# A change to a kernel

A Trainium2 kernel in raw Bass. Each change is traced through the code before it is run; then its result is given, and at the end why.

## The inputs

From the reference program:

~~~python
kernel_name = 'mk_xattn_seq_d1_seqx_r4_994c63'
~~~

The reference program's inputs, by name, type and shape:

~~~text
x: float32 [4, 1024, 256]
ctx_1024: float32 [4, 154, 256]
L0_xattn_W_qkv: float32 [256, 768]
L0_xattn_W_self_out: float32 [256, 256]
L0_xattn_W_q: float32 [256, 256]
L0_xattn_W_kv: float32 [256, 512]
L0_xattn_W_cross_out: float32 [256, 256]
L0_xattn_W1: float32 [256, 1024]
L0_xattn_b1: float32 [1024]
L0_xattn_W2: float32 [1024, 256]
L0_xattn_b2: float32 [256]
L0_xattn_ln1_scale: float32 [256]
L0_xattn_ln1_bias: float32 [256]
L0_xattn_ln2_scale: float32 [256]
L0_xattn_ln2_bias: float32 [256]
L0_xattn_ln3_scale: float32 [256]
L0_xattn_ln3_bias: float32 [256]
~~~

## The kernel

This version passes the check below. Parts that the changes do not touch are left out, as marked.

~~~python
from contextlib import ExitStack
import concourse.bass as bass
from concourse import mybir
ALU = mybir.AluOpType
ACT = mybir.ActivationFunctionType
AX = mybir.AxisListType
F32 = mybir.dt.float32
BF16 = mybir.dt.bfloat16
F32R = mybir.dt.float32r
P = 128
EPS = 1e-6
MASKED = -1e30
# ... lines 13 to 16 left out
):
    B, L, D = x.shape
    LX = ctx_in.shape[1]
    F = w1.shape[1]
    H, DK = 16, 16
    SCALE = float(DK) ** -0.5
    KC = D // P
    FC = F // P
    HF = 512
    TT = HF // P
    NV = DK + 1
    KPX = LX // 2
    NPART = 2
    HALF = P // 2
    KROWS = HALF - NPART
# ... lines 32 to 48 left out
    with ExitStack() as ctx:
        def sb(name, shape, dt=F32):
            return ctx.enter_context(nc.sbuf_tensor(name, shape, dt))
        def sem(name):
            return ctx.enter_context(nc.semaphore(name))
        bank = ctx.enter_context(nc.psum_tensor("bank", [P, 8, HF], F32))
        wqkv_sb = sb("wqkv_sb", [P, KC, 3 * D])
        wso_sb = sb("wso_sb", [P, KC, D])
        wq_sb = sb("wq_sb", [P, KC, D])
        wkv_sb = sb("wkv_sb", [P, KC, 2 * D])
        wco_sb = sb("wco_sb", [P, KC, D])
        with ExitStack() as early:
            def sb_early(name, shape):
                return early.enter_context(nc.sbuf_tensor(name, shape, F32R))
# ... lines 63 to 71 left out
        ident = sb("ident", [P, P])
# ... lines 73 to 80 left out
        nx = nx_mem[:, 0:2 * TT * D].rearrange("p (h t d) -> p h t d", h=2, t=TT)
        nxT = sb("nxT", [P, 2, KC, HF])
        xn = sb("xn", [P, 2, TT, D])
        cT = vst_mem[:, 0:2 * KC * HF].rearrange("p (h k t) -> p h k t", h=2, k=KC)
        stats = sb("stats", [P, 2, TT, 6])
        mv = sb("mv", [P, 2, TT, 2])
        veps = sb("veps", [P, 2, TT])
        rstd = sb("rstd", [P, 2, TT])
# ... lines 89 to 96 left out
        with ExitStack() as room:
            def sb_room(name, shape, dt=F32):
                return room.enter_context(nc.sbuf_tensor(name, shape, dt))
            NPT = 16
# ... lines 101 to 150 left out
        A, C, E = Dense("A", False, 8), Dense("C", True, 4), Dense("E", True, 0)
        x1_stored = [sem(f"x1_stored{i}") for i in range(2)]
# ... lines 153 to 166 left out
        class Attention:
# ... lines 168 to 214 left out
            def tile_use(self, v, n):
                if isinstance(v, int) and v == 0:
                    return n
                return (self.MT + 1) * v + n - (n < self.M0)
            def turn_use(self, v):
                return (self.MT + 1) * (v + 1) - 1 + self.M0 * (v < 4 * B - 1)
        SA = Attention("S", True, L, L // P, q_parts, k_parts, v_aug, self_ctx, [0, 1, 2], [3], [(4, 5), (6, 7)],
# ... lines 222 to 224 left out
        XA = Attention("X", False, LX, 2, qx_parts, kx_parts, vx_aug, cross_ctx, [4, 0, 1], [5], [(2, 3), (6, 7)],
                       units_at=(0, 8, 9, 11, 15, 17), turn_at=4, weigh_at=(1, 0, 3, 2),
                       sums_at=(5, 1), invert_at=(5, 2), back_at=(6, 5), divide_at=(3, 1))
        EARLY_UNITS, EARLY_SLOTS, EARLY_FROM = 2, 12, 20
        n_slots = 6 * EARLY_SLOTS - EARLY_FROM
# ... lines 230 to 242 stand in the diff
        END_RING = {SA: 5, XA: 4}
        def score_bank(a, use):
            at = use - 4 * a.NS * (4 * B - 2)
            if at < 0:
                return a.s_banks[use % a.SB]
            x, y = a.m_banks[1]
            return [*(a.s_banks[(use - at + c) % a.SB] for c in range(a.SB)), y, x][at % END_RING[a]]
        def acc_bank(a, v, hf):
            return a.m_banks[1][0] if a is XA and v >= 4 * B - 2 and hf else a.acc[hf % a.AB]
        def acc_free_for(a, v, hf):
            n = 2 * v + hf
# ... lines 254 to 260 stand in the diff
        def order_heads(copy, dst, src, c, done):
            for k in range(KC):
                for j in range(2):
                    copy(ordered(dst, k, c, j), heads(src, k, c, j)).then_inc(done, 1)
# ... lines 265 to 267 left out
            return w[:, k, P * c:P * c + P].rearrange("p (a j g d) -> p j g d a", g=2, j=2, d=DK)[:, j]
        def keys_of(a, v):
# ... lines 270 to 277 stand in the diff
            eng.memset(k_st[w][:, :, :].rearrange("p i t -> p (i t)").bitcast(F32), 1.0).then_inc(filled, 1)
        def sequence(eng, a, slot):
# ... lines 280 to 283 left out
        def _(sp):
            def load_x(ph, src, b, hf):
                sp.dma_start(xt[:, hf], tokens(src, b, hf)).then_inc(ph.x_in[hf], 16)
            def load_ctx(b):
                sp.dma_start(cx[:, :, :], one(ctx_in, b).rearrange("b (k p) d -> p (b k) d", p=KPX)).then_inc(cx_in, 16)
            for s in range(8):
                sp.sem_inc(A.parts_stored[s], 16)
# ... lines 291 to 307 left out
            def store_a(b, more, ahead, then=None):
                for hf in range(2):
                    for s in range(4):
                        if then and s == 2:
                            then(hf)
                        dst = (q_parts, k_parts)[s // 2]
# ... lines 314 to 338 left out
            def load_stacks(a, v0, b, sides="qk"):
                w, u = v0 % 4, v0 // 2 + 2 * b
                for side, st, src in (("q", q_st, a.q_dram), ("k", k_st, a.k_dram)):
                    for r, part in enumerate(PARTS[side]) if side in sides else ():
                        rows = src[u, part].rearrange("(g r i) t -> g r i t", g=2, i=2)[w % 2]
                        if r < 2 or side == "q":
                            sp.dma_start(st[w][r:P:4, :, :].bitcast(F32), rows).then_inc(a.stack_in[w], 16)
                        else:
                            for j in range(2):
                                sp.dma_start(st[w][HALF * j + r:HALF * j + HALF - 4:4, :, :].bitcast(F32),
                                             rows[DK * j:DK * j + DK - 1]).then_inc(a.stack_in[w], 16)
                        if r == 2:
                            sp.dma_start(st[w][3:P:HALF, :, :].bitcast(F32), rows[DK - 1:2 * DK:DK]).then_inc(a.stack_in[w], 16)
            def load_values(a, v0, b):
# ... lines 353 to 357 left out
                else:
                    src = src.rearrange("b t (c e) -> t (b c) e", c=2)[:, c]
# ... lines 360 to 389 left out
            for s in range(8):
                sp.wait_ge(A.parts_stored[s], 16 + 16 * B)
# ... lines 392 to 395 left out
            def attention(a, then, ahead, behind=lambda w: None):
                def store(v0, b):
                    u = v0 // 2 + 2 * b
                    for hf in range(2):
                        sp.wait_ge(a.oC_ready[hf], 1 + u + 1)
                        sp.dma_start(one(a.out_dram, u).rearrange("u p t -> p (u t)")[:, HF * hf:HF * hf + HF],
                                     oC[:, hf]).then_inc(a.oC_stored[hf], 16)
                def window(v0, b):
                    v = v0 + 4 * b
                    if v0 + 3 < 4 * B and (v0 or a is SA):
                        if v0:
# ... lines 407 to 412 stand in the diff
                    if v0 + 3 < 4 * B and v0 % 2 == 0:
                        sp.wait_ge(a.pv_done, PROBS_STEPS + a.NS * v)
# ... lines 415 to 433 left out
            def load_dense(ph, src, cdram, b, hf):
                load_x(ph, src, b, hf)
                sp.dma_start(cT[:, hf], cdram[bass.ds(2 * b, 2)].rearrange("c p t -> p c t")[:, :, HF * hf:HF * hf + HF]
                             ).then_inc(ph.x_in[hf], 16)
# ... lines 438 to 446 left out
            def sums_c(b, hf, more):
                sp.wait_ge(C.xn_done, 2 + 2 * (2 * b + hf) + 2)
                sp.dma_start(tokens(x1_dram, b, hf), xn[:, hf]).then_inc(x1_stored[hf], 16)
                if more:
                    load_dense(C, x, self_ctx, b + 1, hf)
            def keys_x(v):
                sp.wait_ge(k_spare, v + 1)
                load_stacks(XA, v, 0, "k")
            def ahead_c():
                for v in range(2):
                    keys_x(v)
                sums_c(0, 0, True)
                keys_x(2)
                sums_c(0, 1, True)
            attention(SA, first_c, ahead_c)
            def products_c(b, hf):
# ... lines 463 to 498 stand in the diff
                        sp.wait_ge(XA.oC_stored[half], 16 + 16 * 2 * B)
                sp.dma_start(cT[:, hf], cross_ctx[bass.ds(2 * b, 2)].rearrange("c p t -> p c t")[:, :, HF * hf:HF * hf + HF]
# ... lines 501 to 506 stand in the diff
                if w in FIRST_E:
                    hf, part = divmod(FIRST_E.index(w), 2)
                    if part:
# ... lines 510 to 515 left out
            def store_e(b, left):
                for hf in range(2):
                    n = 2 * b + hf
                    if left > hf:
                        sp.wait_ge(E.xn_done, 2 + 2 * n + 4)
                        load_c(b + 1 + hf, 1 - hf)
                    for t0, t1 in ((0, TT),) if left or not hf else ((0, 2), (2, TT)):
                        sp.wait_ge(y_done, 2 + 2 * n + t1 // 2)
                        sp.dma_start(tokens(out, b, hf)[:, t0:t1],
                                     xn[:, hf, t0:t1]).then_inc(y_stored[hf], 16)
                    if left:
                        load_x(E, x1_dram, b + 1, hf)
            sp.wait_ge(E.xn_done, 2 + 2)
# ... lines 529 to 532 left out
            store_e(B - 1, 0)
            for hf in range(2):
# ... lines 535 to 545 stand in the diff
                    last = pe.matmul(dst, w[:, k, cols], src[:, k, :], start=(k == 0), stop=(k == KC - 1))
                return last
            def product(dst, terms, between=None):
                for j, (a_hi, a_lo, b_hi, b_lo) in enumerate(terms):
                    if between and j:
                        between(j - 1)
                    pe.matmul(dst, a_hi, b_lo, start=(j == 0), stop=False)
# ... lines 553 to 562 stand in the diff
                if v0 or n >= ring:
                    pe.wait_ge(a.m_free, use - ring + 1)
                for y, (i, qb) in enumerate(divmod(x, 8) for x in blocks):
                    masked = a.causal and k0 + keys == P * (qb + 1)
                    for j in range(2):
                        h0 = HALF * j
                        last = pe.matmul(banks[:, j, keys * y:keys * y + keys], q_st[w][h0:h0 + KROWS, i, P * qb:P * qb + P],
                                         keys_of(a, v0)[h0:h0 + KROWS, i, k0:k0 + keys], start=True, stop=not masked)
                    if masked:
                        end = keys * y + keys
                        for e0, width in ((HALF, P), (0, HALF)):
                            for j in range(2):
                                h0 = HALF * j
# ... lines 576 to 594 stand in the diff
                    pe.wait_ge(A.nxT_ready, KC * (2 * b + hf + 1) + i + 1)
                for t in range(2 * i, 2 * i + 2):
                    last = product(bank[:, i, D * (t % 2):D * (t % 2) + D],
# ... lines 598 to 601 left out
                last.then_inc(v_ready, 1)
                between(hf, 7 + 4 * i)
# ... lines 604 to 610 stand in the diff
                    pe.wait_ge(nxT_low_a, KC * n + KC)
                    for s in range(4):
# ... lines 613 to 616 left out
                        use, j = 10 * b + 4 * hf + s, 2 * s if s < 3 else 8
                        pe.wait_ge(A.lo_ready, 10 + use - 1)
                        product(bank[:, 2 + s % 2], [(wqk_hi[:, k, P * s:P * s + P], wqk_lo[:, k, P * s:P * s + P],
                                                      nxT_hi[:, hf, k, :], nxT_lo[:, hf, k, :]) for k in range(KC)],
                                lambda _, j=j: between(hf, j)).then_inc(A.p_ready, 1)
# ... lines 622 to 631 left out
                    if hf == 0:
                        pe.wait_ge(v_evac, 2 + 5 * b + 1)
                        pe.wait_ge(cx_in, 16 * b + 16)
                        for k in range(KC):
                            for kb in range(2):
                                last = pe.transpose(bank[:, 0, LX * k + KPX * kb:LX * k + KPX * kb + KPX],
# ... lines 638 to 647 left out
                for kb in range(2):
                    ks = slice(KPX * kb, KPX * kb + KPX)
                    last = product(bank[0:KPX, 0, D * kb:D * kb + D],
                                   [(cxT_hi[:, k, ks], cxT_lo[:, k, ks], wvx_hi[:, k, :], wvx_lo[:, k, :]) for k in range(KC)])
                last.then_inc(v_ready, 1)
# ... lines 653 to 658 left out
            def attention(a, ahead):
                pe.sem_inc(a.pv_done, PROBS_STEPS)
                def scores(v0, b, s, i):
                    v, w = v0 + 4 * b, v0 % 4
                    hf, kb, lo, n = a.steps[s]
                    use = 4 * (a.NS * v0 + s) + i
                    if s == 0 and i == 0:
# ... lines 666 to 672 stand in the diff
                        pe.wait_ge(a.m_free, (a.MT + 1) * 4 * B)
                    rows = slice(HALF * (i % 2), HALF * (i % 2) + HALF)
                    pe.matmul(bank[:, score_bank(a, use), 0:n], keys_of(a, v0)[rows, i // 2, P * kb:P * kb + P],
                              q_st[w][rows, i // 2, lo:lo + n], start=True, stop=True).then_inc(a.st_ready, 1)
                def weigh(v0, b, s):
# ... lines 678 to 681 left out
                    if kb == 0:
                        pe.wait_ge(a.acc_free, acc_free_for(a, v, hf))
                        if a is XA and v == 4 * B - 2 and hf:
                            pe.wait_ge(a.m_free, (a.MT + 1) * 4 * B)
                    if s in a.diag:
                        pe.wait_ge(a.mask_done, a.ND * v + 2 * a.diag.index(s) + 2)
                    else:
                        pe.wait_ge(a.exp_done, a.SB + 4 * (a.NS * v + s) + 4)
                    for i in range(4):
                        pt = (4 * (a.NS * v0 + s) + i) % NPT
                        col = 8 * NV * kb + NV * (2 * i + w % 2)
                        last = pe.matmul(bank[32 * i:32 * i + 32, acc_bank(a, v0, hf), lo - HF * hf:lo - HF * hf + n],
                                         v_cur[w // 2][:, col:col + 32],
                                         probs[:, pt, 0:n], start=(kb == 0), stop=(s == a.last[hf]))
                    last.then_inc(a.pv_done, 1)
                def slot(q, b):
                    v0, s = q // a.NS, q % a.NS
                    for i in range(5):
# ... lines 700 to 724 stand in the diff
            def ahead_c(step):
# ... lines 726 to 732 stand in the diff
                for hf in range(2):
# ... lines 734 to 742 stand in the diff
                            project_c(b + 1, hf, i)
                        between(i)
                    pe.wait_ge(C.nxT_ready, 2 * n + 2)
                    for c in range(2):
                        pe.wait_ge(C.lo_ready, 2 + 2 * n + c - 1)
                        project(bank[:, c], wqx_sb, slice(P * c, P * c + P), nxT[:, hf]).then_inc(C.p_ready, 1)
# ... lines 749 to 757 stand in the diff
                pe.wait_ge(c_lo, KC * n + KC)
                pe.wait_ge(E.xn_done, 2 + 2 * n + i - 1)
                for t in range(2 * i, 2 * i + 2):
                    last = product(bank[:, o_bank + i, D * (t % 2):D * (t % 2) + D],
                                   [(cT_hi[:, hf, k, P * t:P * t + P], cT_lo[:, hf, k, P * t:P * t + P], wco_hi[:, k, :],
                                     wco_lo[:, k, :]) for k in range(KC)])
                last.then_inc(E.o_ready, 1)
            def ahead_e(step):
                if step == 0:
                    pe.wait_ge(XA.m_free, (XA.MT + 1) * 4 * B - 1)
# ... lines 768 to 783 left out
            def dense_e(b, more):
                for hf in range(2):
                    n = 2 * b + hf
                    ahead = hf == 0 or more
# ... lines 788 to 797 left out
                    for i in range(2):
                        pe.wait_ge(y_done, 2 + 2 * n + i - 1)
                        for t in range(2 * i, 2 * i + 2):
                            if t == 0:
                                part_in(0)
                            last = product(bank[:, 6 + i, D * (t % 2):D * (t % 2) + D],
# ... lines 804 to 813 left out
        def _(act):
# ... lines 815 to 818 left out
            def scaled(ph, i, n, hf, b0):
                for k in range(KC):
                    act.wait_ge(ph.tp_ready, 2 * n + k + 1)
                    act.activation(nxT[:, hf, k, :], bank[:, b0 + k, :], ACT.Identity, bias=lnb_sb[:, i, k:k + 1],
                                   scale=lns_sb[:, i, k:k + 1]).then_inc(ph.nxT_ready, 1)
            def high(ph, use, dst, src):
                act.wait_ge(ph.p_ready, use + 1)
                act.copy(dst, src).then_inc(ph.hi_ready, 1)
# ... lines 827 to 835 left out
            def dense_a(b, more):
# ... lines 837 to 861 left out
                for kb in range(2):
                    last = act.copy(vstx[:, kb, :, 0:DK], bank[0:KPX, 0, D * kb:D * kb + D].rearrange("p (h d) -> p h d", d=DK))
# ... lines 864 to 878 left out
            for k in range(KC):
                act.copy(wvx_hi[:, k, :], wkv_sb[:, k, D:2 * D]).then_inc(w_high_a, 1)
# ... lines 881 to 883 left out
            def attention(a, ahead):
                def slot(q, b):
                    v0, s = q // a.NS, q % a.NS
                    if v0 >= 4 * B:
                        return
                    v = v0 + 4 * b
                    n = a.steps[s][3]
                    step = a.NS * v + s
                    act.wait_ge(a.pv_done, step + 1)
                    if a is SA and q < PROBS_STEPS:
# ... lines 894 to 913 stand in the diff
                    for c in range(2):
                        act.wait_ge(C.parts_stored[2 * hf + c], 16 * b + 16)
                        high(C, 2 * n + c, parts_c[:, hf, c, 0, :], bank[:, c, :])
            def context_high(b, hf, k):
                act.wait_ge(c_in[hf], 16 * b + 16)
                act.copy(cT_hi[:, hf, k], cT[:, hf, k]).then_inc(c_hi, 1)
            def scaled_e(n, hf):
                scaled(E, 2, n, hf, 2)
# ... lines 922 to 928 stand in the diff
                    for f in range(FC + 1):
                        if f < FC:
                            act.wait_ge(h_ready, FC * n + f + 1)
                            act.wait_ge(h_lo, FC * n + f + 1)
                            act.activation(hT[:, f % HRING, :], bank[:, 1 - f % 2, :], ACT.Relu, bias=b1_sb[:, f:f + 1]).then_inc(h_evac, 1)
# ... lines 934 to 944 left out
        def _(dve):
# ... lines 946 to 962 left out
            def bn_stats(src, hf, ts):
                for t in ts:
                    last = dve.bn_stats(stats[:, hf, t, :], src[:, hf, t, :])
                return last
            def moments(ph, src, n, hf, ts=range(TT)):
                if src is xn:
                    dve.wait_ge(ph.xn_done, 2 + 2 * n + 2)
                bn_stats(src, hf, ts).then_inc(ph.stat_done, 1)
                dve.wait_ge(ph.stat_done, n + 1)
                dve.sem_inc(ph.stat_seen, 1)
# ... lines 973 to 991 stand in the diff
                                  ).then_inc(a.m_free, 1)
# ... lines 993 to 1001 stand in the diff
                dve.tensor_scalar(nm[:, par, 0, :], bank[0:32, m, 0:P], -1.0, None, ALU.mult).then_inc(a.nm_hi, 1)
# ... lines 1003 to 1013 stand in the diff
            def tokens_low(n, hf, k):
                dve.wait_ge(nxT_high_a, KC * n + k + 1)
                dve.tensor_tensor(nxT_lo[:, hf, k, :], nxT[:, hf, k, :], nxT_hi[:, hf, k, :].bitcast(F32),
                                  ALU.subtract).then_inc(nxT_low_a, 1)
# ... lines 1018 to 1024 stand in the diff
                        moments_a(b + 1, hf)
                    for s in range(4):
                        j = 2 * s if s < 3 else 8
                        between(hf, j)
                        low(A, 10 * b + 4 * hf + s, parts[:, hf, s], bank[:, 2 + s % 2, :])
# ... lines 1030 to 1070 left out
            def attention(a, ahead):
                def turn_sums(v0, b, hf):
                    v = v0 + 4 * b
                    dve.wait_ge(a.oN_done, 2 + 2 * v + hf - 1)
                    dve.wait_ge(a.pv_done, PROBS_STEPS + a.NS * v + a.last[hf] + 1)
                    dve.transpose(oT[:, hf].rearrange("p c d -> p (c d)"), bank[:, acc_bank(a, v0, hf), :]).then_inc(a.acc_free, 1)
# ... lines 1077 to 1080 left out
                def turn_back(v0, b, hf):
                    v, u = v0 + 4 * b, v0 // 2 + 2 * b
                    dve.wait_ge(a.oN_done, 2 + 2 * v + hf + 1)
                    dve.wait_ge(a.oC_stored[hf], 16 * u + 16)
# ... lines 1085 to 1092 stand in the diff
                                turn_sums(v1, 0, hf)
                        for hf in range(2):
                            v1 = v0 - hf
                            if n == a.invert_at[hf] and v1 >= 0:
                                invert(v1, 0, hf)
                        for hf in range(2):
                            v1 = v0 - hf
# ... lines 1100 to 1110 stand in the diff
                            turn_sums(v1, 0, hf)
                            invert(v1, 0, hf)
                        v1, s1 = divmod(q - TAIL, a.NS)
                        if 4 * B - 2 - hf <= v1 and v1 % 2 and s1 == a.last[hf]:
                            turn_back(v1, 0, hf)
                    ahead(q - (4 * B - 2) * a.NS)
# ... lines 1117 to 1120 left out
            def residual(ph, b, hf, i, o_bank, per):
                n = 2 * b + hf
                dve.wait_ge(ph.x_in[hf], per * b + per)
                dve.wait_ge(ph.o_ready, 2 * n + i + 1)
                dve.tensor_tensor(xn[:, hf, 2 * i:2 * i + 2, :], xt[:, hf, 2 * i:2 * i + 2, :],
                                  bank[:, o_bank + i, :].rearrange("p (t d) -> p t d", t=2), ALU.add).then_inc(ph.xn_done, 1)
            def sums_c(b, hf):
                dve.wait_ge(x1_stored[hf], 16 * b + 16)
                for i in range(2):
                    residual(C, b, hf, i, 4, 32)
                moments(C, xn, 2 * b + hf, hf)
            def ahead_c(step):
                if step in (9, 17):
                    sums_c(0, step // 16)
                if step == 15:
                    dve.wait_ge(SA.pv_done, PROBS_STEPS + (4 * B - 2) * SA.NS)
                    normalize(C, xn, 0, 0)
            attention(SA, ahead_c)
            def dense_c(b, more):
                for hf in range(2):
# ... lines 1141 to 1147 stand in the diff
                    if more:
                        sums_c(b + 1, hf)
                    between(1)
                    for c in range(2):
# ... lines 1152 to 1160 stand in the diff
            def scaled_low(n, hf):
                for k in range(KC):
                    dve.wait_ge(nxT_high, 2 * n + k + 1)
                    dve.tensor_tensor(nT_lo[:, hf, k, :], nxT[:, hf, k, :], nT_hi[:, hf, k, :].bitcast(F32),
                                      ALU.subtract).then_inc(nxT_low, 1)
            def sums_e(b, hf, i, o_bank=4):
                dve.wait_ge(y_stored[hf], 16 * b + 16)
                residual(E, b, hf, i, o_bank, 16)
            def ahead_e(step):
                if step == 0:
                    dve.wait_ge(w_ffn, 16 * 2)
                    dve.wait_ge(XA.st_ready, 4 * XA.NS * (4 * B - 2))
# ... lines 1173 to 1195 left out
            def dense_e(b, more):
                for hf in range(2):
                    n = 2 * b + hf
                    ahead = hf == 0 or more
# ... lines 1200 to 1224 left out
        def _(pool):
# ... lines 1226 to 1243 left out
            def deviation(ph, n, hf):
                pool.wait_ge(ph.var_ready, n + 1)
                pool.tensor_tensor(veps[:, hf, :], mv[:, hf, :, 1], eps_sb[:, :], ALU.add).then_inc(ph.eps_done, 1)
                pool.wait_ge(ph.eps_done, n + 1)
                pool.tensor_tensor(rstd[:, hf, :], veps[:, hf, :], minus_half[:, :], ALU.pow).then_inc(ph.rstd_ready, 1)
# ... lines 1249 to 1287 left out
            def attention(a, ahead):
                def mask(v0, b, s):
                    for p in range(2):
                        use = 4 * (a.NS * v0 + s) + 2 * p
                        pool.wait_ge(a.exp_done, a.SB + use + 2 + 4 * b * 4 * a.NS)
                        pool.sem_inc(a.exp_seen, 1)
                        tri = probs[:, use % NPT:use % NPT + 2, 0:P]
                        pool.affine_select(out=tri, in_=tri, compare_op=ALU.is_ge, fill=0.0, base=0,
                                           pattern=[[0, 2], [1, P]], channel_multiplier=-1).then_inc(a.mask_done, 1)
                def divide(v0, b, hf):
                    v, g, u = v0 + 4 * b, v0 % 2, v0 // 2 + 2 * b
                    if not g:
                        pool.wait_ge(a.oC_ready[hf], 1 + u)
                    pool.wait_ge(a.rs_done, 2 * v + hf + 1)
                    pool.tensor_tensor(oN[:, hf, :, DK * g:DK * g + DK], oT[:, hf, :, 0:DK],
                                       rs[:, hf, :].unsqueeze(2).to_broadcast([P, 16, DK]), ALU.mult).then_inc(a.oN_done, 1)
                def slot(q, b):
                    v0, s = q // a.NS, q % a.NS
                    for hf in range(2):
                        v1 = v0 - hf
                        if s == a.divide_at[hf] and 0 <= v1 < 4 * B:
                            divide(v1, b, hf)
                    if v0 < 4 * B and s in a.diag:
                        mask(v0, b, s)
                    ahead(q - (4 * B - 2) * a.NS)
                sequence(pool, a, slot)
# ... lines 1314 to 1317 left out
            def ahead_c(step):
# ... lines 1319 to 1329 left out
                if step in (11, 19):
                    deviation(C, step // 16, step // 16)
            attention(SA, ahead_c)
            spare_keys(3)
            def dense_c(b, more):
                for hf in range(2):
# ... lines 1336 to 1345 stand in the diff
                pool.wait_ge(E.nx_ready, n + 1)
                pool.tensor_tensor(xt[:, hf], xn[:, hf], b2_sb[:, :].unsqueeze(1).to_broadcast([P, TT, D]),
                                   ALU.add).then_inc(xb_ready, 1)
            def ahead_e(step):
                if step in (-3, -2, -1, 0):
                    hf, k = divmod(step + 3, KC)
                    pool.wait_ge(c_in[hf], 16)
                    pool.wait_ge(XA.st_ready, 4 * XA.NS * (4 * B - 3))
# ... lines 1354 to 1359 stand in the diff
                    pool.wait_ge(w_ffn, 16 * 2)
                    pool.wait_ge(XA.st_ready, 4 * XA.NS * 4 * B)
                    pool.wait_ge(w_high, 1)
                    pool.tensor_copy(w2_hi, w2_sb[:, :, :]).then_inc(w_high, 1)
            attention(XA, ahead_e)
# ... lines 1365 to 1394 left out
~~~

## The check

Each version is built for the chip and then run in the instruction-level simulator with its race detector on. The run must end, and the outputs must be finite and agree with the reference within bounds. A version can fail by a data race, a semaphore race, a deadlock, NaN or inf, wrong values, a read of memory that it has not written, or a refusal by the build. The simulator fills memory that was never written with NaN and refuses most reads of bytes that still belong to an earlier tile.

## Change 1, to the kernel above

~~~diff
--- before.py
+++ after.py
@@ -230,13 +230,21 @@
         early_slots = [[]] * EARLY_FROM + [
             [(x // SA.MT, x % SA.MT) for x in range(2 * SA.MT * i // n_slots, 2 * SA.MT * (i + 1) // n_slots)]
             for i in range(n_slots)]
-        EARLY_X = {3: (3,), 4: (1, 3), 5: (1, 3), 6: (0, 1, 2, 3), 7: (0, 1, 2)}
-        LATE_X = 6
+        NC, HALF_STEPS = 2 * B - 2, 16
+        EARLY_X = {3: (3,), 4: (0, 1, 2, 3, 3), 5: (0, 1, 1, 2, 3, 3)}
+        LATE_X = 4
         places_x = [(n, j) for n in EARLY_X for j in EARLY_X[n]]
-        early_x = {place: divmod(x, XA.MT) for x, place in enumerate(places_x)}
-        assert len(places_x) == 2 * XA.MT and LATE_X == 2 * B - 2
-        def ring_x(n):
-            return 1 if n < LATE_X else 2
+        early_x = {place: [divmod(x, XA.MT) for x, p in enumerate(places_x) if p == place] for place in places_x}
+        assert len(places_x) == 2 * XA.MT and LATE_X == NC - 2
+        RING_X = (sum(n < LATE_X for n, _ in places_x), 2 * XA.MT + 1, (XA.MT + 1) * (2 * HALF_STEPS // XA.NS + 2) - XA.M0)
+        assert RING_X[0] % 2 and RING_X[2] % 2
+        def ring_of(a, use):
+            return 1 if a is XA and (use < RING_X[0] or RING_X[1] <= use < RING_X[2]) else 2
+        nx_late = partsx[:, :, :, :].bitcast(F32).rearrange("p c s t -> p (c s t)").rearrange("p (t d) -> p t d", t=TT)
+        parts_late = [w[:, :, :].bitcast(F32R).rearrange("p k n -> p (k n)")[:, 0:NPART * HF].rearrange("p (s t) -> p s t", s=NPART)
+                      for w in (wqkv_sb, wkv_sb)]
+        def late_part(n, c):
+            return parts_late[c] if n >= NC else parts_c[:, n % 2, c]
         def tokens_bank(n):
             return 6 if n < LATE_X else 4
         PROJECT_AT = (1, 2)
@@ -254,7 +262,7 @@
             return 2 + n - a.AB + 1 - (a is XA and n > 2 * (4 * B - 2))
         def score_free(a, use):
             at = use - 4 * a.NS * (4 * B - 2)
-            return a.SB + use + 1 - (a.SB if at < a.SB else 4 if at < 5 else END_RING[a])
+            return a.SB + use + 1 - (a.SB if at < a.SB else min(at + 1, END_RING[a]))
         LAG = 2
         TAIL = LAG + 1
         PROBS_STEPS = NPT // 4
@@ -270,8 +278,8 @@
             width = a.nkb * P
             at = 0 if a.causal else width * (v // 4)
             return k_st[v % 4][:, :, at:at + width]
-        def unit_banks(a, use, ring):
-            x, y = a.m_banks[use % ring]
+        def unit_banks(a, use):
+            x, y = a.m_banks[use % ring_of(a, use)]
             return bank[:, x:y + 1, :]
         def fill_stacks(eng, w, filled):
             eng.memset(q_st[w][:, :, :].rearrange("p i t -> p (i t)").bitcast(F32), 0.0).then_inc(filled, 1)
@@ -407,6 +415,9 @@
                             sp.wait_ge(a.st_ready, 4 * a.NS * v)
                         else:
                             sp.wait_ge(st_filled, 6)
+                        if a is XA and (v0 + 3) % 4 == 0:
+                            for s in range(4):
+                                sp.wait_ge(C.parts_stored[s], 16 + 16 * ((v0 + 3) // 4 + 1))
                         load_stacks(a, v0 + 3, b, "qk" if a.causal else "q")
                     if v0 + 1 < 4 * B:
                         rows(a, v0 + 1, b)
@@ -463,36 +474,30 @@
                 for c in range(2):
                     sp.wait_ge(C.lo_ready, 2 + 2 * (2 * b + hf) + c + 1)
                     sp.dma_start(one(qx_parts, 2 * b + c).rearrange("u s p t -> p (u s) t")[:, :, HF * hf:HF * hf + HF],
-                                 parts_c[:, hf, c].bitcast(F32)).then_inc(C.parts_stored[2 * hf + c], 16)
+                                 late_part(2 * b + hf, c).bitcast(F32)).then_inc(C.parts_stored[2 * hf + c], 16)
             for hf in range(2):
                 sums_c(1, hf, True)
                 products_c(0, hf)
             for hf in range(2):
                 sp.wait_ge(SA.oC_stored[hf], 16 + 16 * 2 * B)
-            sums_c(2, 0, True)
+            sums_c(2, 0, False)
             for s in range(4):
                 sp.wait_ge(C.parts_stored[s], 16 + 16)
             load_stacks(XA, 0, 0, "q")
             products_c(1, 0)
-            sums_c(2, 1, True)
+            sums_c(2, 1, False)
             products_c(1, 1)
             load_stacks(XA, 1, 0, "q")
             for hf in range(2):
-                sums_c(3, hf, False)
-                products_c(2, hf)
-                if hf:
-                    keys_x(3)
-                    load_stacks(XA, 2, 0, "q")
-            products_c(3, 0)
+                load_dense(C, x, self_ctx, 3, hf)
+            products_c(2, 0)
+            keys_x(3)
+            load_stacks(XA, 2, 0, "q")
             rows(XA, 0, 0)
-            products_c(3, 1)
             sp.wait_ge(v_spare, 2)
             load_values(XA, 1, 0)
+            products_c(2, 1)
             load_stacks(XA, 3, 0, "q")
-            for s in range(4):
-                sp.wait_ge(C.parts_stored[s], 16 + 16 * B)
-            for s in range(2):
-                sp.wait_ge(x1_stored[s], 16 + 16 * B)
             def load_c(b, hf):
                 if b == B - 1:
                     for half in range(2):
@@ -501,6 +506,15 @@
                              ).then_inc(c_in[hf], 16)
             FIRST_E = (5, 7, 9, 11)
             def first_e(w):
+                hf, part = divmod(w, HALF_STEPS // XA.NS)
+                if hf < 2 and part == 2:
+                    sums_c(B - 1, hf, False)
+                if 0 < hf < 3 and part == 0:
+                    products_c(B - 1, hf - 1)
+                if w in (FIRST_E[0], FIRST_E[2]):
+                    half = FIRST_E.index(w) // 2
+                    sp.wait_ge(C.xn_done, 2 + 2 * (NC + half) + 2)
+                    sp.wait_ge(x1_stored[half], 16 + 16 * B)
                 if w == FIRST_E[1]:
                     for half in range(2):
                         sp.wait_ge(XA.oC_stored[half], 16 + 16 * 2)
@@ -535,11 +549,12 @@
                 sp.wait_ge(y_stored[hf], 16 + 16 * B + 16 * hf)
         @block.tensor
         def _(pe):
-            def transposes(ph, n, hf, b0):
+            def transposes(ph, n, hf, b0, src=None):
                 pe.wait_ge(ph.nx_ready, n + 1)
+                src = nx[:, hf] if src is None else src
                 for k in range(KC):
                     for t in range(TT):
-                        last = pe.transpose(bank[:, b0 + k, P * t:P * t + P], nx[:, hf, t, P * k:P * k + P], ident[:, :])
+                        last = pe.transpose(bank[:, b0 + k, P * t:P * t + P], src[:, t, P * k:P * k + P], ident[:, :])
                     last.then_inc(ph.tp_ready, 1)
             def project(dst, w, cols, src):
                 for k in range(KC):
@@ -553,10 +568,11 @@
                     pe.matmul(dst, a_lo, b_hi, start=False, stop=False)
                     last = pe.matmul(dst, a_hi, b_hi, start=False, stop=(j == len(terms) - 1))
                 return last
-            def max_tile(a, v0, b, n, ring):
+            def max_tile(a, v0, b, n):
                 v, w = v0 + 4 * b, v0 % 4
                 blocks, k0, keys, _ = a.tiles[n]
-                use, banks = a.tile_use(v, n), unit_banks(a, a.tile_use(v0, n), ring)
+                use, banks = a.tile_use(v, n), unit_banks(a, a.tile_use(v0, n))
+                ring = ring_of(a, use)
                 if n == 0:
                     n_q, n_k = TRANSFERS["q"], TRANSFERS["k"]
                     pe.wait_ge(a.stack_in[w], 16 * (n_q * (v0 // 4 + 1) + n_k * (v0 // 4 + 1 if a.causal else 1)))
@@ -576,19 +592,20 @@
                                 last = pe.matmul(banks[:, j, end - width:end], eye[h0:h0 + HALF, e0:e0 + P],
                                                  below[h0:h0 + HALF, 0:width], start=False, stop=width == HALF)
                 last.then_inc(a.m_ready, 1)
-            def turn(a, v0, b, ring):
+            def turn(a, v0, b):
                 v, par = v0 + 4 * b, v0 % 2
-                use, m = a.turn_use(v0) + 4 * b * (a.MT + 1), a.m_banks[a.turn_use(v0) % ring][0]
+                use = a.turn_use(v0) + 4 * b * (a.MT + 1)
+                ring, m = ring_of(a, use), a.m_banks[use % ring_of(a, use)][0]
                 if a.causal:
                     pe.wait_ge(a.mxc_ready, v + 1)
                 pe.wait_ge(a.m_free, use - (min(a.M0, ring - 1) if v0 < 4 * B - 1 else 0))
                 src = mxc[:, par] if a.causal else mx[:, par, 0]
                 pe.transpose(bank[0:32, m, 0:P], src, ident[:, :]).then_inc(a.m_ready, 1)
-            def first_tiles(a, tiles, ring):
+            def first_tiles(a, tiles):
                 for v, n in tiles:
                     if v == 1 and n == a.M0:
-                        turn(a, 0, 0, ring)
-                    max_tile(a, v, 0, n, ring)
+                        turn(a, 0, 0)
+                    max_tile(a, v, 0, n)
             pe.wait_ge(consts_ok, 1)
             def values_a(b, hf, i, ahead, between):
                 if ahead:
@@ -604,7 +621,7 @@
             def dense_a(b, more, early=None):
                 def between(hf, j):
                     if early:
-                        first_tiles(SA, early[EARLY_SLOTS * hf + j], EARLY_UNITS)
+                        first_tiles(SA, early[EARLY_SLOTS * hf + j])
                 for hf in range(2):
                     n = 2 * b + hf
                     ahead = hf == 0 or more
@@ -666,7 +683,7 @@
                         pe.wait_ge(a.rows_in[v0 % 2], 4 * 16 * (v0 // 2 + 2 * b + 1))
                     pe.wait_ge(a.exp_done, score_free(a, use))
                     if a is XA and use in (1, 2):
-                        pe.wait_ge(C.lo_ready, 2 * 2 * B + use)
+                        pe.wait_ge(C.lo_ready, 2 * NC + use)
                     if use == 4 * a.NS * (4 * B - 2) + a.SB:
                         pe.wait_ge(a.m_free, (a.MT + 1) * 4 * B - 1)
                     if a is SA and use == 4 * a.NS * (4 * B - 2) + 4:
@@ -700,25 +717,26 @@
                         if i == (a.weigh_at[s] if v0 < 4 * B - 2 else 4) and 0 <= q - LAG < 4 * B * a.NS:
                             weigh((q - LAG) // a.NS, b, (q - LAG) % a.NS)
                         if 5 * s + i == a.turn_at and v0 + 1 < 4 * B:
-                            turn(a, v0 + 1, b, a.MB)
+                            turn(a, v0 + 1, b)
                         for n in range(a.MT):
                             if a.units_at[n] == 5 * s + i and v0 + 2 < 4 * B:
-                                max_tile(a, v0 + 2, b, n, a.MB)
+                                max_tile(a, v0 + 2, b, n)
                         if i < 4 and v0 < 4 * B:
                             scores(v0, b, s, i)
-                    if v0 >= 4 * B - 2:
-                        ahead(q - (4 * B - 2) * a.NS)
+                    ahead(q - (4 * B - 2) * a.NS)
+                    if a is XA:
+                        late_c(*divmod(q, HALF_STEPS))
                 sequence(pe, a, slot)
             pe.wait_ge(v_evac, 2 + 5 * B)
             pe.wait_ge(A.lo_ready, 10 + 10 * B)
-            def project_c(b, hf, i, ts=range(2)):
+            def project_c(b, hf, i, ts=range(2), o_bank=4):
                 n = 2 * b + hf
                 if 0 in ts:
                     pe.wait_ge(C.x_in[hf], 32 * b + 32)
                     pe.wait_ge(C.xn_done, 2 + 2 * n + i - 1)
                 for t in ts:
                     for k in range(KC):
-                        last = pe.matmul(bank[:, 4 + i, D * t:D * t + D], cT[:, hf, k, P * (2 * i + t):P * (2 * i + t) + P],
+                        last = pe.matmul(bank[:, o_bank + i, D * t:D * t + D], cT[:, hf, k, P * (2 * i + t):P * (2 * i + t) + P],
                                          wso_sb[:, k, :], start=(k == 0), stop=(k == KC - 1))
                 if 1 in ts:
                     last.then_inc(C.o_ready, 1)
@@ -726,7 +744,7 @@
                 if step == 1:
                     pe.wait_ge(SA.m_free, (SA.MT + 1) * 4 * B)
                     pe.wait_ge(w_late, 16 * 4)
-                if step % 2 and step < 16:
+                if step % 2 and 0 < step < 16:
                     project_c(0, step // 8, step // 4 % 2, (step // 2 % 2,))
             attention(SA, ahead_c)
             def dense_c(b, more):
@@ -734,9 +752,9 @@
                     n = 2 * b + hf
                     def between(j):
                         if (n, j) in early_x:
-                            first_tiles(XA, [early_x[n, j]], ring_x(n))
+                            first_tiles(XA, early_x[n, j])
                     if n == LATE_X:
-                        pe.wait_ge(C.xn_done, 2 + 2 * 2 * B)
+                        pe.wait_ge(C.xn_done, 2 + 2 * NC)
                     transposes(C, n, hf, tokens_bank(n))
                     for i in range(2):
                         if more:
@@ -749,9 +767,25 @@
                         between(2 + c)
             pe.wait_ge(SA.exp_done, SA.SB + 4 * 4 * B * SA.NS)
             pe.wait_ge(w_ordered, 2 * 2 * KC)
-            for b in range(B - 1):
+            for b in range(B - 2):
                 dense_c(b, True)
-            dense_c(B - 1, False)
+            dense_c(B - 2, False)
+            def late_c(hf, r):
+                n = NC + hf
+                if hf > 1:
+                    return
+                if r in (1, 2):
+                    if hf:
+                        pe.wait_ge(C.lo_ready, 2 + 2 * (n - 1) + r)
+                    elif r == 1:
+                        pe.wait_ge(XA.m_free, RING_X[1])
+                    project_c(B - 1, hf, r - 1, o_bank=6)
+                if r == 10:
+                    transposes(C, n, hf, 6, nx_late)
+                if r in (13, 14):
+                    c = r - 13
+                    pe.wait_ge(C.nxT_ready, 2 * n + 2)
+                    project(bank[:, 6 + c], wqx_sb, slice(P * c, P * c + P), nxT[:, hf]).then_inc(C.p_ready, 1)
             pe.wait_ge(SA.acc_free, 2 + 2 * 4 * B)
             def project_e(b, hf, i, o_bank=4):
                 n = 2 * b + hf
@@ -894,20 +928,20 @@
                         for part in range(2):
                             act.wait_ge(A.parts_stored[2 * q + part], 16 + 16 * B)
                     if a is XA and q == 2:
-                        act.wait_ge(C.lo_ready, 2 + 2 * 2 * B)
+                        act.wait_ge(C.lo_ready, 2 + 2 * NC)
                     if a is XA and q in (2, 3):
                         for c in range(2):
-                            act.wait_ge(C.parts_stored[2 * (q - 2) + c], 16 + 16 * B)
+                            act.wait_ge(C.parts_stored[2 * (q - 2) + c], 16 + 16 * (B - 1))
                     for i in range(4):
                         act.wait_ge(a.st_ready, 4 * step + i + 1)
                         use = 4 * (a.NS * v0 + s) + i
                         act.activation(probs[:, use % NPT, 0:n], bank[:, score_bank(a, use), 0:n], ACT.Exp,
                                        scale=SCALE).then_inc(a.exp_done, 1)
-                    ahead(q - (4 * B - 2) * a.NS)
+                    ahead(*divmod(q, HALF_STEPS))
                 sequence(act, a, slot)
             act.wait_ge(A.lo_ready, 10 + 10 * B)
-            attention(SA, lambda step: None)
-            for b in range(B):
+            attention(SA, lambda hf, r: None)
+            for b in range(B - 1):
                 for hf in range(2):
                     n = 2 * b + hf
                     scaled(C, 1, n, hf, tokens_bank(n))
@@ -922,7 +956,18 @@
                 for k in range(KC):
                     act.wait_ge(E.nxT_ready, 2 * n + k + 1)
                     act.copy(nT_hi[:, hf, k, :], nxT[:, hf, k, :]).then_inc(nxT_high, 1)
-            attention(XA, lambda step: None)
+            def late_c(hf, r):
+                n = NC + hf
+                if hf > 1:
+                    return
+                if r == 11:
+                    scaled(C, 1, n, hf, 6)
+                if r in (14, 15):
+                    c = r - 14
+                    if hf:
+                        act.wait_ge(C.parts_stored[c], 16 + 16 * B)
+                    high(C, 2 * n + c, late_part(n, c)[:, 0, :], bank[:, 6 + c, :])
+            attention(XA, late_c)
             def dense_e(b, more):
                 for hf in range(2):
                     n = 2 * b + hf
@@ -973,19 +1018,20 @@
                 for t in range(TT):
                     last = dve.bn_aggr(mv[:, hf, t, :], stats[:, hf, t, :])
                 last.then_inc(ph.var_ready, 1)
-            def normalize(ph, src, n, hf):
+            def normalize(ph, src, n, hf, dst=None):
                 dve.wait_ge(ph.rstd_ready, n + 1)
+                dst = nx[:, hf] if dst is None else dst
                 for t in range(TT):
-                    last = dve.tensor_scalar(nx[:, hf, t, :], src[:, hf, t, :], mv[:, hf, t, 0:1], rstd[:, hf, t:t + 1],
+                    last = dve.tensor_scalar(dst[:, t, :], src[:, hf, t, :], mv[:, hf, t, 0:1], rstd[:, hf, t:t + 1],
                                              ALU.subtract, ALU.mult)
                 last.then_inc(ph.nx_ready, 1)
             def low(ph, use, part, src):
                 dve.wait_ge(ph.hi_ready, use + 1)
                 dve.tensor_tensor(part[:, 1, :], src, part[:, 0, :].bitcast(F32), ALU.subtract).then_inc(ph.lo_ready, 1)
-            def max_tile(a, v0, b, n, ring):
+            def max_tile(a, v0, b, n):
                 v, par = v0 + 4 * b, v0 % 2
                 blocks, _, keys, part = a.tiles[n]
-                use, banks = a.tile_use(v, n), unit_banks(a, a.tile_use(v0, n), ring)
+                use, banks = a.tile_use(v, n), unit_banks(a, a.tile_use(v0, n))
                 dve.wait_ge(a.m_ready, use + 1)
                 dve.tensor_reduce(mx[:, par, part].rearrange("p (j y) -> p j y", j=2)[:, :, blocks.start:blocks[-1] + 1:blocks.step],
                                   banks[:, :, 0:len(blocks) * keys].rearrange("p j (y k) -> p j y k", k=keys), AX.X, ALU.max
@@ -993,9 +1039,10 @@
                 if a.causal and n == a.MT - 1:
                     dve.wait_ge(a.m_free, use + 1)
                     dve.tensor_tensor(mxc[:, par], mx[:, par, 0], mx[:, par, 1], ALU.max).then_inc(a.mxc_ready, 1)
-            def negate(a, v0, b, ring):
+            def negate(a, v0, b):
                 v, par = v0 + 4 * b, v0 % 2
-                use, m = a.turn_use(v0) + 4 * b * (a.MT + 1), a.m_banks[a.turn_use(v0) % ring][0]
+                use = a.turn_use(v0) + 4 * b * (a.MT + 1)
+                m = a.m_banks[use % ring_of(a, use)][0]
                 if v0 >= 2:
                     dve.wait_ge(a.rows_in[par], 4 * 16 * (v0 // 2 + 2 * b))
                 dve.wait_ge(a.m_ready, use + 1)
@@ -1003,11 +1050,11 @@
                 dve.wait_ge(a.nm_hi, v + 1)
                 dve.scalar_tensor_tensor(nm[:, par, 1, :], bank[0:32, m, 0:P], -1.0, nm[:, par, 0, :].bitcast(F32),
                                          ALU.mult, ALU.subtract).then_inc(a.m_free, 1)
-            def first_tiles(a, tiles, ring):
+            def first_tiles(a, tiles):
                 for v, n in tiles:
                     if v == 1 and n == a.M0:
-                        negate(a, 0, 0, ring)
-                    max_tile(a, v, 0, n, ring)
+                        negate(a, 0, 0)
+                    max_tile(a, v, 0, n)
             def moments_a(b, hf):
                 dve.wait_ge(A.x_in[hf], 16 * b + 16)
                 moments(A, xt, 2 * b + hf, hf)
@@ -1018,7 +1065,7 @@
             def dense_a(b, more, early=None):
                 def between(hf, j):
                     if early:
-                        first_tiles(SA, early[EARLY_SLOTS * hf + j], EARLY_UNITS)
+                        first_tiles(SA, early[EARLY_SLOTS * hf + j])
                 for hf in range(2):
                     n = 2 * b + hf
                     if more:
@@ -1085,8 +1132,10 @@
                     dve.transpose(oC[:, hf, :], oN[:, hf].rearrange("p c d -> p (c d)")).then_inc(a.oC_ready[hf], 1)
                 def window(v0):
                     for n in range(a.MT + 1):
+                        if a is XA:
+                            late_c(*divmod(v0, HALF_STEPS // a.NS), n)
                         if n == a.M0:
-                            negate(a, v0 + 1, 0, a.MB)
+                            negate(a, v0 + 1, 0)
                         for hf in range(2):
                             v1 = v0 - hf
                             if n == a.sums_at[hf] and v1 >= 0:
@@ -1100,11 +1149,11 @@
                             if n == a.back_at[hf] and v1 >= 0 and v1 % 2:
                                 turn_back(v1, 0, hf)
                         if n < a.MT:
-                            max_tile(a, v0 + 2, 0, n, a.MB)
+                            max_tile(a, v0 + 2, 0, n)
                 def slot(q):
                     v0, s = q // a.NS, q % a.NS
                     if v0 + 1 < 4 * B and s == a.turn_at // 5:
-                        negate(a, v0 + 1, 0, a.MB)
+                        negate(a, v0 + 1, 0)
                     for hf in range(2):
                         v1, s1 = divmod(q - LAG, a.NS)
                         if 4 * B - 2 - hf <= v1 < 4 * B and s1 == a.last[hf]:
@@ -1141,7 +1190,7 @@
                     n = 2 * b + hf
                     def between(j):
                         if (n, j) in early_x:
-                            first_tiles(XA, [early_x[n, j]], ring_x(n))
+                            first_tiles(XA, early_x[n, j])
                     if hf == 0 or more:
                         normalize(C, xn, n + 1, 1 - hf)
                     between(0)
@@ -1152,9 +1201,27 @@
                         low(C, 2 * n + c, parts_c[:, hf, c], bank[:, c, :])
                         between(2 + c)
             dve.wait_ge(SA.pv_done, PROBS_STEPS + 4 * B * SA.NS)
-            for b in range(B - 1):
+            for b in range(B - 2):
                 dense_c(b, True)
-            dense_c(B - 1, False)
+            dense_c(B - 2, False)
+            def late_c(hf, w, n):
+                x = NC + hf
+                if w == 0 and n == 0 and 0 < hf < 3:
+                    low(C, 2 * (x - 1) + 1, late_part(x - 1, 1), bank[:, 7, :])
+                if hf > 1:
+                    return
+                if w == 1 and n in (0, 2):
+                    if n == 0:
+                        dve.wait_ge(x1_stored[hf], 16 * (B - 1) + 16)
+                    residual(C, B - 1, hf, n // 2, 6, 32)
+                if w == 1 and n == 3:
+                    moments(C, xn, x, hf)
+                if w == 2 and n == 1:
+                    if hf:
+                        dve.wait_ge(C.tp_ready, KC * x)
+                    normalize(C, xn, x, hf, nx_late)
+                if w == 3 and n == XA.MT:
+                    low(C, 2 * x, late_part(x, 0), bank[:, 6, :])
             def context_low(n, hf, k):
                 dve.wait_ge(c_hi, KC * n + k + 1)
                 dve.tensor_tensor(cT_lo[:, hf, k], cT[:, hf, k], cT_hi[:, hf, k].bitcast(F32), ALU.subtract).then_inc(c_lo, 1)
@@ -1336,10 +1403,9 @@
                     n = 2 * b + hf
                     if more:
                         deviation(C, n + 2, hf)
-            for b in range(B - 1):
+            for b in range(B - 2):
                 dense_c(b, True)
-            dense_c(B - 1, False)
-            pool.wait_ge(C.tp_ready, KC * 2 * B)
+            pool.wait_ge(C.tp_ready, KC * NC)
             for c in range(2):
                 pool.memset(v_cur[c][:, 8 * NV:2 * 8 * NV], 0.0).then_inc(v_spare, 1)
             def biased_e(n, hf):
@@ -1354,6 +1420,9 @@
                     pool.tensor_copy(cT_hi[:, hf, k], cT[:, hf, k]).then_inc(c_hi, 1)
                     pool.wait_ge(c_hi, KC * hf + k + 1)
                     pool.tensor_tensor(cT_lo[:, hf, k], cT[:, hf, k], cT_hi[:, hf, k].bitcast(F32), ALU.subtract).then_inc(c_lo, 1)
+                hf, r = divmod(step + (4 * B - 2) * XA.NS, HALF_STEPS)
+                if hf < 2 and r == 6:
+                    deviation(C, NC + hf, hf)
                 if step == 2:
                     deviation(E, 0, 0)
                 if step == 8:
~~~

### Trace

1. The diff, in its order.
- Constants: NC, HALF_STEPS, EARLY_X, LATE_X, RING_X and `ring_of`. New buffers: `nx_late` over `partsx`, `parts_late` over `wqkv_sb` and `wkv_sb`.
- `score_free` takes `min(at + 1, END_RING[a])`; `unit_banks` takes its ring from `ring_of`.
- SP: new `C.parts_stored` waits in `window`, `late_part` as store source, loads reordered, and the b = B-1 sums and products moved into `first_e`.
- PE: `transposes` gets `src`, `max_tile` and `turn` use `ring_of`, `ahead` runs on every slot, `late_c` uses banks 6 and 7.
- ACT: `late_c` with `scaled` and `high`; changed `parts_stored` counts.
- DVE: `normalize` gets `dst`; `late_c` gets residual, moments, normalize and two lows.
- Pool: two deviations move into `ahead_e`; the `tp_ready` wait becomes `KC * NC`.

2. Sizes. The old assert gives 6 = 2B-2, so B = 4 and NC = 6. `len(places_x) == 2 * XA.MT`, and the old places number 1+2+2+4+3 = 12, so MT = 6. The new places number 1+5+6 = 12. HF = 512 and two key blocks give XA.NS = 4. Turn at 4 falls after only unit 0, so M0 = 1; its assignment is left out, but `RING_X[2] % 2` also needs it odd. RING_X = (1, 13, 7*10-1 = 69).

3. Which bank pair has each XA use? `m_banks` is [(2,3),(6,7)]. Use 0 has ring 1, pair (2,3). Uses 1..12 have ring 2, so odd uses take (6,7). Uses 13..68 take (2,3). From 69 on, odd uses take (6,7) again. Use 13 is `tile_use(2,0)` = 14-1, in window 0; use 69 is `tile_use(10,0)` = 70-1, in window 8.

4. Does use 1 hit tokens still in (6,7)? It is place (4,0), with no `m_free` wait because n = 1 < 2. `tokens_bank(3)` = 6, yet PE waited for `C.nxT_ready, 2 * n + 2` of n = 3 before its projections, so ACT had finished reading. Tokens 4 use banks 4 and 5, behind `C.xn_done, 2 + 2 * NC` = 14, which is all 12 residuals of n = 0..5. Closed.

5. Does the switch to ring 1 hold? Use 13 waits for `m_free` ≥ 13, so use 12 is done. `late_c` at hf = 0, r = 1 waits for `XA.m_free, RING_X[1]` = 13 before it writes bank 6; uses 1..11 are released too. Closed.

6. Late piece n = 6. Slots 1 and 2: PE projects into 6 and 7. DVE window 1 does both residuals, then moments. Pool deviates at r = 6, and DVE normalizes in window 2. PE transposes at slot 10 behind `nx_ready` 7, which follows the residual reads on DVE. ACT scales at 11. PE projects at 13 and 14 behind `nxT_ready` 14. ACT highs run at 14 and 15, and the lows come at the end of window 3 and the start of window 4. This chain moves forward without a cycle.

7. Piece n = 7 reuses bank 6 at slot 17. Is the last reader of piece 6 awaited? `pe.wait_ge(C.lo_ready, 2 + 2 * (n - 1) + r)` gives 15 and then 16; use 12 raises it to 15 and use 13 to 16. Both banks are released. `nx_late` is rewritten behind `C.tp_ready, KC * x` = 14, after piece 6's transposes. `parts_late[c]` is rewritten behind `parts_stored[c]` ≥ 80 = 16+64. Closed.

8. Space: one part takes NPART*HF = 1024 elements; `wqkv_sb` holds 2*768 and `wkv_sb` 2*512. It fits. The earlier readers of `partsx` stand partly in left-out lines.

9. Who releases banks 6 and 7 after piece 7? PE slot 30 (r = 14) writes bank 7 with `project(bank[:, 6 + c] ...)`. ACT slot 31, after its four exps, reads it by `high(C, 15, ...)`. DVE reads it in window 8 before n = 0, through `low(C, 2 * (x - 1) + 1, late_part(x - 1, 1), bank[:, 7, :])`, with x = 8.

10. PE at slot 32, i = 0: `a.units_at[0] == 0`, so `max_tile(a, 10, b, 0)` is issued, use 69, banks (6,7). Its loop over j writes both banks. The waits before it are `stack_in[2]`, and with ring = 2 `pe.wait_ge(a.m_free, 68)`.

11. Does `m_free` ≥ 68 cover the reads? It says use 67, `max_tile(9,4)`, has been reduced. DVE performs use 68 and only then window 8's low on bank 7. The value 68 comes earlier than both, and PE already waited for it at use 68 (ring 1, 68-1+1). The semaphore says nothing of the low.

12. Does `stack_in[2]` cover it? Stack 10 is loaded in SP window 7, where `(v0 + 3) % 4` = 2, so the new `parts_stored` wait is not taken. The wait present is `a.st_ready`, which PE raises. `products_c(3, 1)`, which does wait for lo 17 and 18, belongs to w = 8. The call site of `behind` is left out, but window 7's stack loads precede window 8's work if w is the window number.

13. Do other PE waits help? `late_c(2, r)` returns. `scores` waits for `C.lo_ready` only at uses 1 and 2. Scores of slot 31 wait for exps at most a few uses back, while ACT's high on bank 7 follows slot 31's last exp; `weigh` runs at i = 1, after the tile. The turn of v = 8 waits only on `m_free`. So ACT's read in slot 31 and DVE's read in window 8 are both unordered against PE's write of bank 7.

14. Is it also likely in time? PE has only slot 31's scores and one tile between the projection of bank 7 and use 69, while ACT must finish four exps and then copy, and DVE must wait for that copy. The Trainium skill's PSUM page says the chip does not arbitrate between engines in one bank and quadrant, so a semaphore must order these accesses. A later write could also corrupt the low half, but the detector meets the unordered access first.

15. Other places, briefly. Use 70 on (2,3) waits for `m_free` 69, so use 68 is done. At `at` = 4 `score_free` takes min(5, END_RING[a]), which is 4 for XA and 5 for SA; for SA that is a stricter or equal lag over its ring. No cycle appears: `first_e` at w = 4 and w = 8 waits only on lows already fed by slots 14, 15, 30 and 31.

16. Forecast: the return of the maximum tiles to banks 6 and 7 at use 69 has no wait on `C.lo_ready` 18, in contrast with the reuse in step 7. The expected first failure is a race on bank 7 between PE's tile and the ACT and DVE reads of the last late projection. The remaining doubt lies in the left-out SP call site.

Verdict before the run: it fails with a data race (chance of passing: 12 in 100).

### Result

The version failed with a data race.

~~~text
PsumBankConflict: PSUM bank conflict (core 0): Activation READ(bank) and the earlier PE WRITE(bank) both use PSUM bank 7, partitions 0-31, and nothing orders them: the earlier instruction is PE instruction #4647 and engine Activation is only synchronized with PE instructions through #4641.
Prior Instruction I-7421 :  PE Matmult out=[dt.float32@bank_set+3892:[[4096, 128], [1, 154]]] in=[dt.float32r@k_st2_set+131584:[[2048, 62], [1, 154]], dt.float32r@q_st2_set+131328:[[2048, 62], [1, 128]]] start_tensor_calc=True stop_tensor_calc=True tile_size=(64, 128) tile_position=(64, 0)  update:S[X_m_ready]++1
Current Instruction I-12160 : ACT TensorCopy wait:S[C_p_ready]>=16 out=[dt.float32r@wkv_sb_set:[[1024, 128], [1, 512]]] in=[dt.float32@bank_set+3584:[[4096, 128], [1, 512]]]  update:S[C_hi_ready]++1
~~~

## Why change 1 failed

Another version passed the same check. Against the failing version:

~~~diff
--- before.py
+++ after.py
@@ -236,7 +236,7 @@
         places_x = [(n, j) for n in EARLY_X for j in EARLY_X[n]]
         early_x = {place: [divmod(x, XA.MT) for x, p in enumerate(places_x) if p == place] for place in places_x}
         assert len(places_x) == 2 * XA.MT and LATE_X == NC - 2
-        RING_X = (sum(n < LATE_X for n, _ in places_x), 2 * XA.MT + 1, (XA.MT + 1) * (2 * HALF_STEPS // XA.NS + 2) - XA.M0)
+        RING_X = (sum(n < LATE_X for n, _ in places_x), 2 * XA.MT + 1, (XA.MT + 1) * (2 * HALF_STEPS // XA.NS + 2) - XA.M0 + 2)
         assert RING_X[0] % 2 and RING_X[2] % 2
         def ring_of(a, use):
             return 1 if a is XA and (use < RING_X[0] or RING_X[1] <= use < RING_X[2]) else 2
@@ -573,6 +573,8 @@
                 blocks, k0, keys, _ = a.tiles[n]
                 use, banks = a.tile_use(v, n), unit_banks(a, a.tile_use(v0, n))
                 ring = ring_of(a, use)
+                if a is XA and use == RING_X[2]:
+                    pe.wait_ge(C.lo_ready, 2 + 2 * 2 * B)
                 if n == 0:
                     n_q, n_k = TRANSFERS["q"], TRANSFERS["k"]
                     pe.wait_ge(a.stack_in[w], 16 * (n_q * (v0 // 4 + 1) + n_k * (v0 // 4 + 1 if a.causal else 1)))
~~~

`RING_X[2]` is (6+1)·(8+2)-1 = 69, so `ring_of` returns XA's tiles to the bank pair (6,7) from use 69, `max_tile(a, 10, b, 0)`, at slot 32.

The last late projection, use 15, is written to bank 7 at the end of slot 30. ACT copies it at the end of slot 31 with `high(C, 2 * n + c, ...)`, which waits for `C_p_ready` >= 16. DVE reads it at the start of window 8.

The tile's `m_free` wait is 69-2+1 = 68. It counts only maximum tiles and turns, and names neither reader. The message fits: the PE write at offset 3892 = 3584 + 2·154 lies in bank 7 and takes `k_st2`. The ACT copy to `wkv_sb` is `late_part(7, 1)`.

Adding 2 makes the threshold 71, so uses 69 and 70 stay on (2,3). The added wait `C.lo_ready` >= 18 holds use 71 until the last low, which itself follows the high. Both readers are covered, so this is a cure.

The rule is in the message and in the Trainium skill's PSUM page: accesses of two engines to one bank and quadrant need ordering. A chip could be harmed too, by a collision or by overwritten data (not run).

The starting kernel projected this piece into banks 0 and 1 in `dense_c`, before `attention(XA, ...)`.

The trace in hindsight. The forecast was right, and steps 9 to 11 decided it.

Step 14 is false: "only slot 31's scores and one tile". With `units_at` 15 and 17, slot 31 holds two tiles (uses 67 and 68), and `weigh` runs too.

Step 15 is false: "for SA that is a stricter or equal lag". At `at` = 4 the subtrahend rises from 4 to 5, so the wait is weaker by one exp. The separate SA `m_free` wait at that use stays.

Step 2 inferred M0 = 1 from `turn_at` and `units_at`, since its assignment is left out. Step 12 left the `behind` call site open; the message settles that it does not order this pair. The unordered DVE read is not in the message. The second diff shows its cover as well.

To carry over. When late work borrows PSUM banks from a ring, check that the first ring use after the loan waits on the borrower's last reader. The ring's own free count does not include it when the value waited for comes earlier than that read, as 68 does here.
